# A change to a kernel

A Trainium2 kernel in raw Bass. Each change is traced through the code before it is run; then its result is given, and at the end why.

## The inputs

The reference program's inputs, by name, type and shape:

~~~text
L0_attn_inputs: float32 [32, 256, 128]
L0_attn_Wq: float32 [128, 64]
L0_attn_Wk: float32 [128, 64]
L0_attn_Wg1: float32 [128, 16]
L0_attn_Wg2: float32 [16, 64]
L0_attn_Wv: float32 [128, 128]
L0_attn_Wg: float32 [128, 128]
L0_attn_bg: float32 [128]
L0_attn_Wo: float32 [128, 128]
L0_ffn_router_w: float32 [8, 128]
L0_ffn_w1: float32 [8, 128, 256]
L0_ffn_w2: float32 [8, 256, 128]
~~~

## The kernel

This version passes the check below. Parts that the changes do not touch are left out, as marked.

~~~python
from contextlib import ExitStack
import concourse.bass as bass
from concourse import mybir
ALU = mybir.AluOpType
ACT = mybir.ActivationFunctionType
AX_X = mybir.AxisListType.X
F32 = mybir.dt.float32
F16 = mybir.dt.float16
U32 = mybir.dt.uint32
I32 = mybir.dt.int32
P = 128
TILES = 4
TOK = TILES * P
HEADS, DK, DV = 16, 4, 8
KW = HEADS * DK
SW = HEADS * DK * DV
EXPERTS = 8
FH = 2
GATE_NORM = 16.0
EPS = 1e-5
CQ, CK, CG, CV, CO, CR, CW = 0, 64, 128, 192, 320, 448, 456
PAIRS = [(a, c) for a in range(EXPERTS) for c in range(a + 1, EXPERTS)]
NC = len(PAIRS)
NT = 64
SLOTS = (NT * P + NC * (P - 1)) // P
SPARE = SLOTS - NT
REGION = NT * P + P
WORDS = 131
PA, PB, TOKEN = 128, 129, 130
RING = 10
FIRST_STEP = 3
LENT = 2
LAST_PASS_STEP = 15
GROUPS = 4
GT = NT // GROUPS
GB = GT // TILES
BACK = 4
def gla_moe_kernel(nc, x, Wq, Wk, Wg1, Wg2, Wv, Wg, bg, Wo, router_w, w1, w2, out):
    blocks = x.shape[0] * x.shape[1] // TOK
    assert blocks * TILES == NT
    slots = nc.dram_tensor("slots", [NC * REGION + SPARE * P, WORDS], F32)
    mixed = nc.dram_tensor("mixed", [NT * P, P], F32)
    xb = x.rearrange("(n s) (c p) d -> n c p s d", s=2, p=P)
    ob = out.rearrange("(n s) (c p) d -> n c p s d", s=2, p=P)
    gb = mixed.rearrange("(n s c p) d -> n c p s d", s=2, c=2, p=P)
    with ExitStack() as ctx:
        def sb(name, shape, dt=F32):
            return ctx.enter_context(nc.sbuf_tensor(name, shape, dt))
        def sem(name):
            return ctx.enter_context(nc.semaphore(name))
        def ps(name, shape=(P, 512), dt=F32):
            return ctx.enter_context(nc.psum_tensor(name, list(shape), dt))
        h_ps = [ps(f"h_ps{i}") for i in range(2)]
        y_ps = [ps(f"y_ps{i}") for i in range(2)]
        turn_ps = ps("turn_ps", (P, 1024), F16)
        state_ps = ps("state_ps")
        misc_ps = [ps(f"misc_ps{i}") for i in range(2)]
        logit_ps, route_ps = (h_ps[0], y_ps[0]), h_ps[1]
        xs = sb("xs", [P, NT, P])
        row = sb("row", [P, NT, WORDS])
        xt = [sb(f"xt{b}", [P, 2, TOK], F16) for b in range(blocks)]
        wall_hi, wall_lo = sb("wall_hi", [P, CW], F16), sb("wall_lo", [P, CW], F16)
        w1_hi = [sb(f"w1_hi{f}", [P, EXPERTS * P], F16) for f in range(FH)]
        w1_lo = [sb(f"w1_lo{f}", [P, EXPERTS * P], F16) for f in range(FH)]
        w2_sb = [sb(f"w2_sb{f}", [P, EXPERTS * P]) for f in range(FH)]
        wo = sb("wo", [P, P])
        ident, ident16 = sb("ident", [P, P]), sb("ident16", [P, P], F16)
        tri, decay_sum, same_head = sb("tri", [P, P]), sb("decay_sum", [P, P]), sb("same_head", [P, 2, P])
        ones16, late_half, early_half = sb("ones16", [P, P], F16), sb("late_half", [P, 1]), sb("early_half", [P, 1])
        bg_two, ones_two = sb("bg_two", [2, P], F16), sb("ones_two", [2, P], F16)
        minus_half = sb("minus_half", [P, GT])
        expert_at, row_at, pad_at = sb("expert_at", [1, 2 * P], I32), sb("row_at", [1, P], I32), sb("pad_at", [1, NC], I32)
        place_u = sb("place_u", [P, NT], U32)
        proj = [sb(f"proj{i}", [P, TILES, CR]) for i in range(2)]
        q_dec, k_dec = sb("q_dec", [P, TILES, KW]), sb("k_dec", [P, TILES, KW])
        kg_neg, log_g = sb("kg_neg", [P, TILES, KW]), sb("log_g", [P, TILES, KW])
        e_pos, e_neg = sb("e_pos", [P, TILES, KW]), sb("e_neg", [P, TILES, KW])
        o_var, o_r = sb("o_var", [P, TILES * HEADS]), sb("o_r", [P, TILES * HEADS])
        o_ve, o_ln = sb("o_ve", [P, TILES * HEADS]), sb("o_ln", [P, TILES * HEADS])
        span_dec, past, q_turned = sb("span_dec", [P, 1]), sb("past", [P, 2, P]), sb("q_turned", [P, P])
        kv = [sb(f"kv{i}", [P, SW]) for i in range(4)]
        gate_t = sb("gate_t", [P, TILES, P])
        with ExitStack() as early:
            def eb(name, shape, dt=F32):
                return early.enter_context(nc.sbuf_tensor(name, shape, dt))
            w1_raw = eb("w1_raw", [P, EXPERTS, 256])
            wall = eb("wall", [P, CW])
            wg1_in, wg2_in, router_in = eb("wg1_in", [P, 16]), eb("wg2_in", [16, KW]), eb("router_in", [EXPERTS, P])
            wg1_t, vmean, bg_row = eb("wg1_t", [16, P]), eb("vmean", [P, HEADS]), eb("bg_row", [1, P])
            first_half = eb("first_half", [P, P])
            bg_hi, bg_lo = eb("bg_hi", [1, P], F16), eb("bg_lo", [1, P], F16)
            pad = eb("pad", [P, WORDS])
            stats = [eb(f"stats{i}", [P, GT, 6]) for i in range(2)]
            mean_sum, mean_gap, var_sum, gap_sq, var_all, var_eps = (
                eb(n, [P, GT]) for n in ("mean_sum", "mean_gap", "var_sum", "gap_sq", "var_all", "var_eps"))
            rstd, shift = [eb(f"rstd{i}", [P, GT]) for i in range(2)], [eb(f"shift{i}", [P, GT]) for i in range(2)]
            xn = [eb(f"xn{i}", [P, TILES, P]) for i in range(4)]
            rev, code28, iota_p = eb("rev", [P, EXPERTS]), eb("code28", [P, NC]), eb("iota_p", [P, 1])
            step_a, step_b, full = eb("step_a", [P, NC]), eb("step_b", [P, NC]), eb("full", [NC, NT])
            before, upto = eb("before", [P, P], F16), eb("upto", [NC, 2 * NC], F16)
            token = eb("token", [P, NT], I32)
            logit, hit, hit_w, pick = (eb(n, [P, GT, EXPERTS]) for n in ("logit", "hit", "hit_w", "pick"))
            max1, max2, rank1, rank2, gap, gap_t, first, rank_a, rank_b, code, prod_a, share = (
                eb(n, [P, GT]) for n in ("max1", "max2", "rank1", "rank2", "gap", "gap_t", "first", "rank_a", "rank_b",
                                         "code", "prod_a", "share"))
            is_pair, upto_now = eb("is_pair", [P, GT, NC], F16), eb("upto_now", [P, GT, NC], F16)
            group, seen = eb("group", [P, GB + 1, NC], F16), eb("seen", [P, NC], F16)
            class_at, class_row, class_col = eb("class_at", [P, NC]), eb("class_row", [P, NC]), eb("class_col", [NC, 1])
            count, fills, tiles_of, tiles_row, pad_f = (
                eb("count", [NC, 1]), eb("fills", [NC, NT]), eb("tiles_of", [NC, 1]), eb("tiles_row", [NC, P], F16),
                eb("pad_f", [NC, 1]))
            group_base, place = eb("group_base", [P, GB, NC]), eb("place", [P, GT, NC])
            place_f = eb("place_f", [P, GT])
            ended, skip, took_a, took_b, took_r = (eb(n, [P, NC]) for n in ("ended", "skip", "took_a", "took_b", "took_r"))
            row_sum, expert_f = eb("row_sum", [P, 1]), eb("expert_f", [P, 3])
        slot = [sb(f"slot{i}", [P, WORDS]) for i in range(RING)]
        slot_t = [sb(f"slot_t{i}", [P, 2 * P], F16) for i in range(3)]
        h_act = [sb(f"h_act{i}", [P, 512]) for i in range(3)]
        ya = [sb(f"ya{i}", [P, P]) for i in range(2)]
        mix = [sb(f"mix{i}", [P, 2, P]) for i in range(2)]
        mix_t = [sb(f"mix_t{i}", [P, 2, P]) for i in range(2)]
        silu = [sb(f"silu{i}", [P, 2, P]) for i in range(RING // 2)]
        qs = [sb(f"qs{i}", [P, SW]) for i in range(2)]
        o, o_sq = sb("o", [P, TILES, P]), sb("o_sq", [P, TILES, P])
        o_n, go = sb("o_n", [P, TILES, P]), sb("go", [P, TILES, P])
        gate = [sb(f"gate{i}", [P, TILES, P]) for i in range(2)]
        go_t = sb("go_t", [P, TOK])
        back = [sb(f"back{i}", [P, TILES, P]) for i in range(BACK)]
        x_loaded = [sem(f"x_loaded{b}") for b in range(blocks)]
        w_small, w1_loaded, w2_loaded, pad_stored = sem("w_small"), sem("w1_loaded"), sem("w2_loaded"), sem("pad_stored")
        consts, pad_made, tokens_made, w1_high, w1_split = (
            sem("consts"), sem("pad_made"), sem("tokens_made"), sem("w1_high"), sem("w1_split"))
        wprep, wprep_pe, split_done, bg_split = sem("wprep"), sem("wprep_pe"), sem("split_done"), sem("bg_split")
        bias_ready = sem("bias_ready")
        ln_step, rstd_done, shift_done, hi_done, lo_done = (
            sem("ln_step"), sem("rstd_done"), sem("shift_done"), sem("hi_done"), sem("lo_done"))
        xn_done, stats_done = sem("xn_done"), sem("stats_done")
        xt_turned, xt_done, logits_done = sem("xt_turned"), sem("xt_done"), sem("logits_done")
        route, table, gap_done, gap_t_done = sem("route"), sem("table"), sem("gap_done"), sem("gap_t_done")
        counted, totals_done, tiles_counted, fills_summed, experts_known, experts_turned, table_done, places_done = (
            sem("counted"), sem("totals_done"), sem("tiles_counted"), sem("fills_summed"), sem("experts_known"),
            sem("experts_turned"), sem("table_done"), sem("places_done"))
        pads_known, tokens_kept = sem("pads_known"), sem("tokens_kept")
        sent = [sem(f"sent{b}") for b in range(blocks)]
        proj_done, proj_copied = sem("proj_done"), sem("proj_copied")
        kg_neg_done, kg_exp_done, kg_ln_done, log_g_done = (
            sem("kg_neg_done"), sem("kg_exp_done"), sem("kg_ln_done"), sem("log_g_done"))
        decay_done, e_done, q_done, k_done = sem("decay_done"), sem("e_done"), sem("q_done"), sem("k_done")
        kv_done, state_done = sem("kv_done"), sem("state_done")
        past_summed, past_done, q_turned_done, crossed, cross_added = (
            sem("past_summed"), sem("past_done"), sem("q_turned_done"), sem("crossed"), sem("cross_added"))
        qs_done, o_done, o_sq_done, o_var_done, o_ve_done, o_ln_done, o_r_done = (
            sem("qs_done"), sem("o_done"), sem("o_sq_done"), sem("o_var_done"), sem("o_ve_done"), sem("o_ln_done"),
            sem("o_r_done"))
        gate_t_done, gate_done, o_n_done, go_done = sem("gate_t_done"), sem("gate_done"), sem("o_n_done"), sem("go_done")
        go_turned, go_t_done, wo_done, attn_done = sem("go_turned"), sem("go_t_done"), sem("wo_done"), sem("attn_done")
        slot_loaded = [sem(f"slot_loaded{i}") for i in range(RING)]
        slot_turned, slot_t_done, up_done, gelu_done, down_done = (
            sem("slot_turned"), sem("slot_t_done"), sem("up_done"), sem("gelu_done"), sem("down_done"))
        ya_done, mix_done, mix_t_done, silu_done = sem("ya_done"), sem("mix_done"), sem("mix_t_done"), sem("silu_done")
        mixed_out = [sem(f"mixed_out{i}") for i in range(RING)]
        back_loaded, gated_back, summed, stored = (
            [sem(f"back_loaded{i}") for i in range(BACK)], [sem(f"gated_back{i}") for i in range(BACK)], sem("summed"),
            sem("stored"))
        PROJ_SLOTS = (0, 1, 4, 5)
        STATE_SLOTS = (0, 2, 3, 4)
        PAIRS_OF_SLOTS = (SLOTS + 1) // 2
        STEPS = blocks + 2
        CONSTS = 45
        def wait(eng, s, value):
            if value > 0:
                eng.wait_ge(s, value)
        def units(step, e, ahead):
            u = 8 * (step - FIRST_STEP) + e + ahead
            return u if 0 <= u < SLOTS else None
        def last_pass(step, e):
            def due(b):
                return max(8 * LAST_PASS_STEP + b // 2, 8 * (b + 3))
            return [b for b in range(blocks) if min(due(b), 8 * STEPS - 1) == 8 * step + e]
        def last_of_pair(v):
            return min(2 * v + 2, SLOTS)
        def row_hi(t):
            return row[:, t, 0:P // 2].bitcast(F16)
        def row_lo(t):
            return row[:, t, P // 2:P].bitcast(F16)
        def lent(b):
            return 1 <= b < LENT
        ROUTE = 33
        LAST_UNIT_STEP = FIRST_STEP + (SLOTS + 7) // 8
        block = ctx.enter_context(nc.Block())
        @block.sync
        def _(sp):
            def load_x(b):
                for c in range(2):
                    t = TILES * b + 2 * c
                    sp.dma_start(xs[:, t:t + 2, :], xb[b, c]).then_inc(x_loaded[b], 16)
            load_x(0)
            for dst, src in ((wall[:, CQ:CQ + KW], Wq), (wall[:, CK:CK + KW], Wk), (wall[:, CV:CV + P], Wv),
                             (wall[:, CO:CO + P], Wg), (wg1_in[:, :], Wg1), (wg2_in[:, :], Wg2),
                             (router_in[:, :], router_w), (wo[:, :], Wo),
                             (bg_row[:, :], bg.rearrange("(a n) -> a n", a=1))):
                sp.dma_start(dst, src).then_inc(w_small, 16)
            for b in range(1, blocks):
                load_x(b)
            sp.dma_start(w1_raw[:, :, :], w1.rearrange("e d f -> d e f")).then_inc(w1_loaded, 16)
            for f in range(FH):
                sp.dma_start(w2_sb[f][:, :].rearrange("p (e d) -> p e d", d=P),
                             w2[:, f * P:(f + 1) * P, :].rearrange("e p d -> p e d")).then_inc(w2_loaded, 16)
            sp.wait_ge(bg_split, 2)
            sp.dma_start(bg_two[0:1, :], bg_hi[:, :]).then_inc(bias_ready, 16)
            sp.dma_start(bg_two[1:2, :], bg_lo[:, :]).then_inc(bias_ready, 16)
            sp.wait_ge(pad_made, 2)
            for i in range(SPARE):
                sp.dma_start(slots[NC * REGION + i * P:NC * REGION + (i + 1) * P, :], pad[:, :]).then_inc(pad_stored, 16)
            sp.wait_ge(pads_known, 1)
            for c in range(NC):
                at = sp.value_load(pad_at[0:1, c:c + 1], min_val=0, max_val=NC * REGION - P)
                sp.dma_start(slots[bass.ds(at, P), :], pad[:, :]).then_inc(pad_stored, 16)
            sp.wait_ge(table_done, 1)
            sp.wait_ge(pad_stored, 16 * (SPARE + NC))
            for b in range(blocks):
                sp.wait_ge(sent[b], 16 * TILES)
            for u in range(SLOTS):
                wait(sp, mixed_out[u % RING], 16 * (u // RING))
                at = sp.value_load(row_at[0:1, u:u + 1], min_val=0, max_val=NC * REGION + (SPARE - 1) * P)
                sp.dma_start(slot[u % RING][:, :], slots[bass.ds(at, P), :]).then_inc(slot_loaded[u % RING], 16)
            for i in range(RING):
                sp.wait_ge(mixed_out[i], 16 * ((SLOTS - i + RING - 1) // RING))
            def load_back(b):
                wait(sp, summed, b - BACK + 1)
                for c in range(2):
                    sp.dma_start(back[b % BACK][:, 2 * c:2 * c + 2, :], gb[b, c]).then_inc(back_loaded[b % BACK], 16)
            def store(b):
                sp.wait_ge(summed, b + 1)
                for c in range(2):
                    t = TILES * b + 2 * c
                    sp.dma_start(ob[b, c], xs[:, t:t + 2, :]).then_inc(stored, 16)
            for b in range(blocks + BACK):
                if b >= BACK:
                    store(b - BACK)
                if b < blocks:
                    load_back(b)
            sp.wait_ge(stored, 16 * 2 * blocks)
        def outer(eng, b, i):
            if i == 0:
                wait(eng, k_done, b + 1)
                wait(eng, state_done, 4 * b)
            kk = k_dec[:, i, :].rearrange("p (h a k) -> p h a k", h=HEADS, a=1).broadcast_to([P, HEADS, DV, DK])
            vv = proj[b % 2][:, i, CV:CV + P].rearrange("p (h v a) -> p h v a", h=HEADS, a=1).broadcast_to([P, HEADS, DV, DK])
            eng.tensor_tensor(kv[i][:, :].rearrange("p (h v k) -> p h v k", h=HEADS, v=DV), kk, vv,
                              ALU.mult).then_inc(kv_done, 1)
        def key_decay(eng, b):
            wait(eng, e_done, 3 * b + 3)
            wait(eng, past_summed, b)
            wait(eng, kv_done, 4 * b)
            eng.tensor_tensor(k_dec[:, :, :], proj[b % 2][:, :, CK:CK + KW], e_neg[:, :, :], ALU.mult).then_inc(k_done, 1)
        def query_decay(eng, b):
            wait(eng, qs_done, 4 * b)
            eng.tensor_tensor(q_dec[:, :, :], proj[b % 2][:, :, CQ:CQ + KW], e_pos[:, :, :], ALU.mult).then_inc(q_done, 1)
        def gate_out(eng, m):
            wait(eng, o_n_done, m + 1)
            wait(eng, gate_done, m + 1)
            wait(eng, go_turned, m)
            eng.tensor_tensor(go[:, :, :], o_n[:, :, :], gate[m % 2][:, :, :], ALU.mult).then_inc(go_done, 1)
        def gate_back(eng, b):
            eng.wait_ge(attn_done, b + 1)
            eng.wait_ge(back_loaded[b % BACK], 16 * 2 * (b // BACK + 1))
            eng.tensor_tensor(back[b % BACK][:, :, :], back[b % BACK][:, :, :], row[:, TILES * b:TILES * b + TILES, 0:P],
                              ALU.mult).then_inc(gated_back[b % BACK], 1)
        @block.gpsimd
        def _(pool):
# ... lines 272 to 278 left out
            pool.memset(seen[:, :], 0.0).then_inc(consts, 1)
            pool.iota(class_at[:, :], [[REGION, NC]], base=-1, channel_multiplier=0,
                      allow_small_or_imprecise_dtypes=True).then_inc(consts, 1)
            pool.iota(class_col[:, :], [[0, 1]], base=0, channel_multiplier=REGION,
                      allow_small_or_imprecise_dtypes=True).then_inc(consts, 1)
            pool.iota(rev[:, :], [[-1, EXPERTS]], base=EXPERTS, channel_multiplier=0,
                      allow_small_or_imprecise_dtypes=True).then_inc(consts, 1)
            pool.iota(code28[:, :], [[1, NC]], base=1 - NC, channel_multiplier=0,
                      allow_small_or_imprecise_dtypes=True).then_inc(consts, 1)
            pool.iota(iota_p[:, :], [[0, 1]], base=0, channel_multiplier=1,
                      allow_small_or_imprecise_dtypes=True).then_inc(consts, 1)
            pool.iota(full[:, :], [[P, NT]], base=0, channel_multiplier=0,
                      allow_small_or_imprecise_dtypes=True).then_inc(consts, 1)
            made += 8
            pool.wait_ge(consts, made)
            for m, op, base_, rows, cols, n, fill in (
# ... lines 295 to 298 left out
                    (before, ALU.is_ge, -1, -1, 1, P, 0.0)):
                pool.affine_select(out=m[:, :], in_=m[:, :], compare_op=op, fill=fill, base=base_,
                                   pattern=[[cols, n]], channel_multiplier=rows).then_inc(consts, 1)
                made += 1
            for s, base_ in ((0, 0), (1, -KW)):
                m = same_head[:, s, :]
                pool.affine_select(out=m, in_=m, compare_op=ALU.is_ge, fill=0.0, base=base_,
                                   pattern=[[-DK, HEADS], [0, DV]], channel_multiplier=1).then_inc(consts, 1)
                made += 1
            for half, base_ in ((upto[:, 0:NC], 0), (upto[:, NC:2 * NC], -1)):
                pool.affine_select(out=half, in_=half, compare_op=ALU.is_ge, fill=0.0, base=base_,
                                   pattern=[[1, NC]], channel_multiplier=-1).then_inc(consts, 1)
                made += 1
            for i in range(NC - 1):
                (a0, c0), (a1, c1) = PAIRS[i], PAIRS[i + 1]
                if a1 != a0:
                    pool.memset(step_a[:, i:i + 1], float(P * (a1 - a0))).then_inc(consts, 1)
                    pool.memset(step_b[:, i:i + 1], float(P * (c1 - c0))).then_inc(consts, 1)
                    made += 2
            pool.memset(step_b[:, NC - 1:NC], 0.0).then_inc(consts, 1)
            made += 1
            pool.wait_ge(consts, made)
            for s, base_ in ((0, DK - 1), (1, KW + DK - 1)):
                m = same_head[:, s, :]
                pool.affine_select(out=m, in_=m, compare_op=ALU.is_ge, fill=0.0, base=base_,
                                   pattern=[[DK, HEADS], [0, DV]], channel_multiplier=-1).then_inc(consts, 1)
                made += 1
            assert made == CONSTS, made
            def rstd_of(g):
                wait(pool, ln_step, 6 * g + 6)
                wait(pool, xn_done, GB * (g - 1))
                pool.tensor_tensor(rstd[g % 2][:, :], var_eps[:, :], minus_half[:, :], ALU.pow).then_inc(rstd_done, 1)
            def send(g, first_tile, last_tile):
                pool.wait_ge(places_done, g + 1)
                for t in range(GT * g + first_tile, GT * g + last_tile):
                    pool.indirect_dma_start(slots[:, :], bass.IndirectOffsetOnAxis(place_u[:, t:t + 1], 0), row[:, t, :],
                                            None).then_inc(sent[t // TILES], 16)
            pool.iota(token[:, :], [[TOK, blocks], [P, 2], [2 * P, 2]], base=0, channel_multiplier=1).then_inc(tokens_made, 1)
            rstd_of(0)
            pool.wait_ge(pad_made, 1)
            pool.iota(pad[:, TOKEN:TOKEN + 1].bitcast(I32), [[0, 1]], base=NT * P, channel_multiplier=0).then_inc(pad_made, 1)
            rstd_of(1)
            send(0, 0, GT // 2)
            rstd_of(2)
            send(0, GT // 2, GT)
            send(1, 0, GT // 2)
            rstd_of(3)
            send(1, GT // 2, GT)
            for f in range(FH):
                pool.wait_ge(w1_high, f + 1)
                pool.tensor_tensor(w1_lo[f][:, :].rearrange("p (e n) -> p e n", n=P), w1_raw[:, :, f * P:(f + 1) * P],
                                   w1_hi[f][:, :].rearrange("p (e n) -> p e n", n=P), ALU.subtract).then_inc(w1_split, 1)
            send(2, 0, GT)
            key_decay(pool, 0)
            query_decay(pool, 0)
            for i in range(TILES):
                outer(pool, 0, i)
            send(3, 0, GT)
            def send_back(u):
                wait(pool, silu_done, u // 2 + 1)
                pool.indirect_dma_start(mixed[:, :], bass.IndirectOffsetOnAxis(slot[u % RING][:, TOKEN:TOKEN + 1].bitcast(U32), 0),
                                        silu[u // 2 % (RING // 2)][:, u % 2, :], None, bounds_check=NT * P - 1,
                                        oob_is_err=False).then_inc(mixed_out[u % RING], 16)
            for k in range(STEPS):
                for e in range(8):
                    u = units(k, e, -4)
                    if u is not None:
                        send_back(u)
                    if LENT <= k - 1 < blocks and e < 2:
                        outer(pool, k - 1, 2 + e)
                    if LENT <= k - 1 < blocks and e == 7:
                        gate_out(pool, k - 1)
                    if LENT <= k < blocks and e == 6:
                        key_decay(pool, k)
                        outer(pool, k, 0)
                        query_decay(pool, k)
                    if LENT <= k < blocks and e == 7:
                        outer(pool, k, 1)
                    for b in last_pass(k, e):
                        if b % 2 == 1:
                            gate_back(pool, b)
        @block.scalar
        def _(act):
            def high(b):
                wait(act, xn_done, b + 1)
                act.activation(row[:, TILES * b:TILES * b + TILES, 0:P // 2].bitcast(F16), xn[b % 4][:, :, :],
                               ACT.Copy).then_inc(hi_done, 1)
            def normal(b):
                wait(act, shift_done, b // GB + 1)
                wait(act, lo_done, b - 3)
                for j in range(TILES):
                    t = b % GB * TILES + j
                    i = act.activation(xn[b % 4][:, j, :], xs[:, TILES * b + j, :], ACT.Identity,
                                       bias=shift[b // GB % 2][:, t:t + 1], scale=rstd[b // GB % 2][:, t:t + 1])
                i.then_inc(xn_done, 1)
            def gap_tanh(g):
                act.wait_ge(gap_done, g + 1)
                wait(act, route, ROUTE * (g - 1) + 19)
                act.activation(gap_t[:, :], gap[:, :], ACT.Tanh, scale=0.5).then_inc(gap_t_done, 1)
            def keep_turned(b):
                wait(act, xt_turned, b + 1)
                act.activation(xt[b][:, :, :].rearrange("p c t -> p (c t)"), turn_ps[:, :], ACT.Copy).then_inc(xt_done, 1)
            def copy_proj(n, i):
                wait(act, proj_done, 4 * n + i + 1)
                wait(act, kv_done, 4 * (n - 2) + i + 1)
                if i == 0:
                    wait(act, gate_done, n - 1)
                    wait(act, q_done, n - 1)
                    wait(act, log_g_done, n - 1)
                act.activation(proj[n % 2][:, i, :], misc_ps[i % 2][:, 0:CR], ACT.Copy).then_inc(proj_copied, 1)
            def exponentials(m, b, n):
                act.preload_act_table_set("natural_log_exp_and_others")
                if m is not None:
                    wait(act, o_ve_done, m + 1)
                    wait(act, o_r_done, m)
                    act.activation(o_ln[:, :], o_ve[:, :], ACT.Ln).then_inc(o_ln_done, 1)
                if n is not None:
                    wait(act, kg_neg_done, n + 1)
                    wait(act, kg_ln_done, n)
                    act.activation(kg_neg[:, :, :], kg_neg[:, :, :], ACT.Exp).then_inc(kg_exp_done, 1)
                if b is not None:
                    wait(act, decay_done, b + 1)
                    wait(act, q_done, b)
# ... lines 422 to 425 left out
                    act.activation(span_dec[:, :], misc_ps[0][:, TILES * KW:TILES * KW + 1], ACT.Exp,
                                   scale=1.0 / GATE_NORM).then_inc(e_done, 1)
                if m is not None:
                    wait(act, o_ln_done, m + 1)
                    wait(act, o_n_done, m)
                    act.activation(o_r[:, :], o_ln[:, :], ACT.Exp, scale=-0.5).then_inc(o_r_done, 1)
                if n is not None:
                    wait(act, kg_exp_done, n + 1)
                    act.activation(kg_neg[:, :, :], kg_neg[:, :, :], ACT.Ln, bias=1.0).then_inc(kg_ln_done, 1)
            def gelu(u):
                wait(act, up_done, u + 1)
                wait(act, down_done, u - 2)
                act.activation(h_act[u % 3][:, :], h_ps[u % 2][:, :], ACT.Gelu).then_inc(gelu_done, 1)
            def weigh_first(u):
                wait(act, down_done, u + 1)
                wait(act, mix_done, u - 1)
                act.activation(ya[u % 2][:, :], y_ps[u % 2][:, 0:P], ACT.Copy,
                               scale=slot[u % RING][:, PA:PA + 1]).then_inc(ya_done, 1)
            def silu_tanh(v):
                wait(act, mix_done, last_of_pair(v))
                wait(act, silu_done, v - 1)
                n = last_of_pair(v) - 2 * v
                act.activation(mix_t[v % 2][:, 0:n, :], mix[v % 2][:, 0:n, :], ACT.Tanh, scale=0.5).then_inc(mix_t_done, 1)
            def turned_query(b):
                wait(act, past_summed, b + 1)
                wait(act, crossed, b)
                act.activation(q_turned[:, :], misc_ps[1][:, P:2 * P], ACT.Copy).then_inc(q_turned_done, 1)
            def step(k):
                for e in range(8):
                    if units(k, e, 0) is not None:
                        gelu(units(k, e, 0))
                    if units(k, e, -1) is not None:
                        weigh_first(units(k, e, -1))
                    u = units(k, e, -2)
                    if u is not None and (u % 2 == 1 or u == SLOTS - 1):
                        silu_tanh(u // 2)
                    if 1 <= k <= blocks and e == 0:
                        turned_query(k - 1)
                    if 1 <= k <= blocks and e == 6:
# ... lines 465 to 467 left out
                        wait(act, o_var_done, m)
                        act.activation(o_sq[:, :, :], o[:, :, :], ACT.Square).then_inc(o_sq_done, 1)
                    if 2 <= k <= blocks + 1:
                        m = k - 2
                        if e == 2:
                            wait(act, go_turned, m + 1)
                            wait(act, wo_done, m)
                            act.activation(go_t[:, :], misc_ps[0][:, :], ACT.Copy).then_inc(go_t_done, 1)
                        if e == 6:
                            wait(act, wo_done, m + 1)
# ... lines 478 to 488 left out
                    if e == 6 and k <= blocks:
                        exponentials(k - 1 if k >= 1 else None, k if k < blocks else None, k + 1 if k + 1 < blocks else None)
            for b in range(blocks + 1):
                if b < blocks:
# ... lines 493 to 505 left out
                if b == 15:
                    exponentials(None, None, 0)
            for k in range(STEPS):
                step(k)
        @block.vector
        def _(dve):
            def split_small():
                dve.wait_ge(w_small, 16 * 9)
                dve.tensor_reduce(vmean[:, :], wall[:, CV:CV + P].rearrange("p (h v) -> p h v", v=DV), AX_X,
                                  ALU.add).then_inc(wprep, 1)
                dve.tensor_scalar(wall[:, CK:CK + KW], wall[:, CK:CK + KW], DK ** -0.5, None, ALU.mult).then_inc(wprep, 1)
                dve.tensor_copy(bg_hi[:, :], bg_row[:, :]).then_inc(bg_split, 1)
                dve.wait_ge(consts, CONSTS)
# ... lines 519 to 536 left out
            def stats_of(b):
                dve.wait_ge(x_loaded[b], 16 * 2)
                for j in range(TILES):
                    i = dve.bn_stats(stats[b // GB % 2][:, b % GB * TILES + j, :], xs[:, TILES * b + j, :])
                i.then_inc(stats_done, 1)
# ... lines 542 to 556 left out
            def shift_of(g):
                wait(dve, rstd_done, g + 1)
                wait(dve, xn_done, GB * (g - 1))
                dve.scalar_tensor_tensor(out=shift[g % 2][:, :], in0=mean_sum[:, :], scalar=-0.5, in1=rstd[g % 2][:, :],
                                         op0=ALU.mult, op1=ALU.mult).then_inc(shift_done, 1)
            def low(b):
                wait(dve, hi_done, b + 1)
                dve.tensor_tensor(row[:, TILES * b:TILES * b + TILES, P // 2:P].bitcast(F16), xn[b % 4][:, :, :],
                                  row[:, TILES * b:TILES * b + TILES, 0:P // 2].bitcast(F16), ALU.subtract).then_inc(lo_done, 1)
            def negative_abs(n):
                wait(dve, proj_copied, 4 * n + 4)
                wait(dve, log_g_done, n)
                kg = proj[n % 2][:, :, CG:CG + KW]
                dve.scalar_tensor_tensor(out=kg_neg[:, :, :], in0=kg, scalar=-1.0, in1=kg, op0=ALU.mult,
                                         op1=ALU.min).then_inc(kg_neg_done, 1)
            def over(t, n):
                return t.rearrange("p (t a) -> p t a", a=1).broadcast_to([P, GT, n])
# ... lines 574 to 649 left out
            def slot_table():
# ... lines 651 to 653 left out
                dve.tensor_tensor(pad_f[:, :], count[:, :], class_col[:, :], ALU.add).then_inc(table, 1)
                dve.tensor_scalar(fills[:, :], full[:, :], count[:, 0:1], None, ALU.is_lt).then_inc(table, 1)
                dve.wait_ge(table, 3)
                dve.tensor_reduce(tiles_of[:, :], fills[:, :], AX_X, ALU.add).then_inc(table, 1)
# ... lines 658 to 660 left out
                dve.tensor_copy(pad_at[:, :], route_ps[0:1, 0:NC]).then_inc(pads_known, 1)
                dve.tensor_scalar(ended[:, :], route_ps[:, 64:64 + NC], iota_p[:, 0:1], None, ALU.is_le).then_inc(table, 1)
                dve.tensor_scalar(skip[:, :], route_ps[:, 64 + NC:64 + 2 * NC], float(P), float(REGION), ALU.mult,
                                  ALU.add).then_inc(table, 1)
                dve.wait_ge(table, 6)
# ... lines 666 to 680 left out
                dve.tensor_copy(expert_at[0:1, 0:P], route_ps[0:1, P:2 * P])
                dve.tensor_scalar(expert_at[0:1, P:2 * P], route_ps[0:1, 2 * P:3 * P], float(P), None,
                                  ALU.add).then_inc(table_done, 1)
            def log_gate(b):
                wait(dve, kg_ln_done, b + 1)
                wait(dve, decay_done, b)
                dve.scalar_tensor_tensor(out=log_g[:, :, :], in0=proj[b % 2][:, :, CG:CG + KW], scalar=0.0,
                                         in1=kg_neg[:, :, :], op0=ALU.min, op1=ALU.subtract).then_inc(log_g_done, 1)
            def past_of(b):
                wait(dve, past_summed, b + 1)
                wait(dve, q_turned_done, b + 1)
                wait(dve, e_done, 3 * b + 3)
                wait(dve, crossed, b)
                dve.scalar_tensor_tensor(out=past[:, :, :], in0=misc_ps[1][:, 0:P].rearrange("p (a d) -> p a d", a=1).broadcast_to([P, 2, P]),
                                         scalar=span_dec[:, 0:1], in1=same_head[:, :, :],
                                         op0=ALU.mult, op1=ALU.mult).then_inc(past_done, 1)
            def add_cross(b):
                wait(dve, crossed, b + 1)
                wait(dve, o_done, 4 * b + 4)
                dve.tensor_tensor(o[:, 2:TILES, :], o[:, 2:TILES, :],
                                  misc_ps[1][:, 0:2 * P].rearrange("p (s d) -> p s d", s=2), ALU.add).then_inc(cross_added, 1)
            def read_state(b, i):
                wait(dve, o_done, 4 * b + i - 1)
                wait(dve, state_done, 4 * b + i + 1)
                wait(dve, q_done, b + 1)
                qq = q_dec[:, i, :].rearrange("p (h a k) -> p h a k", h=HEADS, a=1).broadcast_to([P, HEADS, DV, DK])
                dve.tensor_tensor(qs[i % 2][:, :].rearrange("p (h v k) -> p h v k", h=HEADS, v=DV),
                                  state_ps[:, :].rearrange("p (h v k) -> p h v k", h=HEADS, v=DV), qq,
                                  ALU.mult).then_inc(qs_done, 1)
            def sum_keys(b, i):
                wait(dve, qs_done, 4 * b + i + 1)
                if i == 0:
                    wait(dve, o_n_done, b)
                dve.tensor_reduce(o[:, i, :].rearrange("p (h v) -> p h v", h=HEADS),
                                  qs[i % 2][:, :].rearrange("p (h v k) -> p h v k", h=HEADS, v=DV), AX_X,
                                  ALU.add).then_inc(o_done, 1)
            def head_var(b):
                wait(dve, o_sq_done, b + 1)
                wait(dve, o_ln_done, b)
                dve.tensor_reduce(o_var[:, :], o_sq[:, :, :].rearrange("p t (h v) -> p (t h) v", v=DV), AX_X,
                                  ALU.add).then_inc(o_var_done, 1)
                wait(dve, o_var_done, b + 1)
                dve.tensor_scalar(o_ve[:, :], o_var[:, :], 16.0 / DV, 16.0 * EPS, ALU.mult,
                                  ALU.add).then_inc(o_ve_done, 1)
            def gate_silu(b):
                wait(dve, gate_t_done, b + 1)
                wait(dve, go_done, b - 1)
                dve.scalar_tensor_tensor(out=gate[b % 2][:, :, :], in0=gate_t[:, :, :], scalar=1.0, in1=proj[b % 2][:, :, CO:CO + P],
                                         op0=ALU.add, op1=ALU.mult).then_inc(gate_done, 1)
            def gated(b):
                wait(dve, o_r_done, b + 1)
                wait(dve, go_done, b)
                dve.tensor_tensor(o_n[:, :, :].rearrange("p t (h v) -> p (t h) v", v=DV),
                                  o[:, :, :].rearrange("p t (h v) -> p (t h) v", v=DV),
                                  o_r[:, :].rearrange("p (h a) -> p h a", a=1).broadcast_to([P, TILES * HEADS, DV]),
                                  ALU.mult).then_inc(o_n_done, 1)
            def add_back(b):
                if b % 2 == 0:
                    gate_back(dve, b)
                dve.wait_ge(gated_back[b % BACK], b // BACK + 1)
                tiles = slice(TILES * b, TILES * b + TILES)
                dve.tensor_tensor(xs[:, tiles, :], xs[:, tiles, :], back[b % BACK][:, :, :], ALU.add).then_inc(summed, 1)
            def keep_slot(u):
                wait(dve, slot_turned, u + 1)
                wait(dve, up_done, u - 2)
                dve.tensor_copy(slot_t[u % 3][:, :], turn_ps[:, 0:2 * P]).then_inc(slot_t_done, 1)
            def add_second(u):
                v = u // 2
                wait(dve, ya_done, u + 1)
                wait(dve, silu_done, v - 1)
                dve.scalar_tensor_tensor(out=mix[v % 2][:, u % 2, :], in0=y_ps[u % 2][:, P:2 * P],
                                         scalar=slot[u % RING][:, PB:PB + 1], in1=ya[u % 2][:, :], op0=ALU.mult,
                                         op1=ALU.add).then_inc(mix_done, 1)
            def silu_of(v):
                wait(dve, mix_t_done, v + 1)
                n = last_of_pair(v) - 2 * v
                for u in range(2 * v, 2 * v + n):
                    wait(dve, mixed_out[u % RING], 16 * (u // RING))
                dve.scalar_tensor_tensor(out=silu[v % (RING // 2)][:, 0:n, :], in0=mix_t[v % 2][:, 0:n, :], scalar=1.0,
                                         in1=mix[v % 2][:, 0:n, :], op0=ALU.add, op1=ALU.mult).then_inc(silu_done, 1)
            dve.memset(pad[:, :], 0.0).then_inc(pad_made, 1)
            for b in range(GB):
                stats_of(b)
                if b == 1:
                    split_small()
            spread(0)
            shift_of(0)
            for b in range(blocks):
                g = b // GB
                if b % GB == 0 and g >= 1:
                    spread(g)
                    shift_of(g)
                low(b)
                if b + GB < blocks:
                    stats_of(b + GB)
                if b == 3:
                    dve.wait_ge(tokens_made, 1)
                    dve.tensor_copy(row[:, :, TOKEN:TOKEN + 1].bitcast(I32).rearrange("p t a -> p (t a)"),
                                    token[:, :]).then_inc(tokens_kept, 1)
                if b == 14:
                    negative_abs(0)
                if b % GB == 0 and g >= 1:
                    top_two(g - 1)
                if b % GB == 1 and g >= 1:
                    places(g - 1)
# ... lines 786 to 790 left out
            for k in range(STEPS):
                for e in range(8):
                    if units(k, e, 2) is not None:
                        keep_slot(units(k, e, 2))
                    if units(k, e, -1) is not None:
                        add_second(units(k, e, -1))
                    u = units(k, e, -3)
                    if u is not None and (u % 2 == 1 or u == SLOTS - 1):
                        silu_of(u // 2)
                    if 1 <= k and k + 1 < blocks and e == 6:
# ... lines 801 to 830 left out
        def _(pe):
# ... lines 832 to 837 left out
            def three(dst, a_hi, a_lo, b_hi, b_lo, stop=True):
                pe.matmul(dst, a_hi, b_hi, start=True, stop=False)
                pe.matmul(dst, a_hi, b_lo, start=False, stop=False)
                return pe.matmul(dst, a_lo, b_hi, start=False, stop=stop)
            def turn_x(b):
                wait(pe, lo_done, b + 1)
                wait(pe, xt_done, b)
                for c, part in enumerate((row_hi, row_lo)):
                    for j in range(TILES):
                        i = pe.transpose(turn_ps[:, c * TOK + j * P:c * TOK + (j + 1) * P], part(TILES * b + j), ident16[:, :])
                i.then_inc(xt_turned, 1)
            def logits(b):
                wait(pe, xt_done, b + 1)
                wait(pe, route, ROUTE * (b // GB - 2) + 6)
                for j in range(TILES):
                    c, t = slice(j * P, (j + 1) * P), TILES * b + j
                    i = three(logit_ps[b // GB % 2][:, t % GT * EXPERTS:(t % GT + 1) * EXPERTS], xt[b][:, 0, c], xt[b][:, 1, c], wall_hi[:, CR:CW],
                              wall_lo[:, CR:CW])
                i.then_inc(logits_done, 1)
            def project(n, i):
# ... lines 858 to 870 left out
                dst = misc_ps[i % 2]
                three(dst[:, 0:CR], xt[n][:, 0, c], xt[n][:, 1, c], wall_hi[:, 0:CR], wall_lo[:, 0:CR], stop=False)
                pe.matmul(dst[:, CO:CO + P], ones_two[:, :], bg_two[:, :], start=False, stop=True).then_inc(proj_done, 1)
            def count_group(g):
                wait(pe, route, ROUTE * g + 27)
                pe.matmul(route_ps[:, 0:NC], before[:, :], group[:, GB, :], start=True, stop=False)
                pe.matmul(route_ps[:, 0:NC], ones16[:, :], seen[:, :], start=False, stop=True).then_inc(counted, 1)
            def tile_table():
                pe.wait_ge(route, ROUTE * (GROUPS - 1) + 29)
                pe.matmul(route_ps[0:NC, 32:33], seen[:, :], ones16[:, 0:1], start=True, stop=True).then_inc(totals_done, 1)
                pe.wait_ge(tiles_counted, 1)
                pe.matmul(route_ps[0:1, 0:NC], pad_f[:, :], ident[0:NC, 0:NC], start=True, stop=True)
                pe.matmul(route_ps[:, 64:64 + 2 * NC], tiles_row[:, :], upto[:, :], start=True, stop=True).then_inc(fills_summed, 1)
                pe.wait_ge(experts_known, 1)
                for i in range(3):
                    m = pe.matmul(route_ps[0:1, (1 + i) * P:(2 + i) * P], expert_f[:, i:i + 1], ident[:, :], start=True, stop=True)
                m.then_inc(experts_turned, 1)
            def states(b, i):
                wait(pe, kv_done, 4 * b + i + 1)
                wait(pe, qs_done, 4 * b + i)
                pe.matmul(state_ps[:, :], tri[:, :], kv[i][:, :], start=True, stop=True).then_inc(state_done, 1)
            def decay(b):
# ... lines 893 to 899 left out
                for s in range(2):
                    dst = misc_ps[0][s * KW:(s + 1) * KW, TILES * KW:TILES * KW + 1]
                    pe.matmul(dst, log_g[:, s, :], late_half[:, :], start=True, stop=False)
                    i = pe.matmul(dst, log_g[:, 2 + s, :], early_half[:, :], start=False, stop=True)
                i.then_inc(decay_done, 1)
            def past_sums(b):
                wait(pe, k_done, b + 1)
                wait(pe, q_done, b + 1)
                if b >= 2:
                    wait(pe, attn_done, b - 1)
                elif b + 1 < blocks:
                    wait(pe, proj_copied, 4 * (b + 1) + 4)
                for s in range(2):
                    pe.matmul(misc_ps[1][s * KW:(s + 1) * KW, 0:P], k_dec[:, s, :], proj[b % 2][:, s, CV:CV + P],
                              start=True, stop=True)
                pe.transpose(misc_ps[1][:, P:2 * P], q_dec[:, 2:TILES, :].rearrange("p t k -> p (t k)"), ident[:, :]).then_inc(past_summed, 1)
            def cross(b):
                wait(pe, past_done, b + 1)
                wait(pe, q_turned_done, b + 1)
                if b + 2 < blocks:
                    wait(pe, proj_copied, 4 * (b + 2) + 2)
                pe.matmul(misc_ps[1][:, 0:2 * P], q_turned[:, :], past[:, :, :].rearrange("p s d -> p (s d)"), start=True,
                          stop=True).then_inc(crossed, 1)
            def turn_slot(u):
                wait(pe, slot_loaded[u % RING], 16 * (u // RING + 1))
                wait(pe, slot_t_done, u)
                for c in range(2):
                    i = pe.transpose(turn_ps[:, c * P:(c + 1) * P], slot[u % RING][:, c * P // 2:(c + 1) * P // 2].bitcast(F16),
                                     ident16[:, :])
                i.then_inc(slot_turned, 1)
            experts = {}
            def read_experts(u):
                experts[u] = [pe.value_load(expert_at[0:1, i * P + u:i * P + u + 1], min_val=0, max_val=P * (EXPERTS - 1))
                              for i in range(2)]
            def up(u):
                wait(pe, slot_t_done, u + 1)
                wait(pe, gelu_done, u - 1)
                xh, xl = slot_t[u % 3][:, 0:P], slot_t[u % 3][:, P:2 * P]
                for i in range(2):
                    for f in range(FH):
                        w = bass.ds(experts[u][i], P)
                        dst = h_ps[u % 2][:, (2 * i + f) * P:(2 * i + f + 1) * P]
                        pe.matmul(dst, w1_hi[f][:, w], xh, start=True, stop=False)
                        pe.matmul(dst, w1_hi[f][:, w], xl, start=False, stop=False)
                        m = pe.matmul(dst, w1_lo[f][:, w], xh, start=False, stop=True)
                m.then_inc(up_done, 1)
            def down(u):
                wait(pe, gelu_done, u + 1)
                wait(pe, mix_done, u - 1)
                for i in range(2):
                    for f in range(FH):
                        m = pe.matmul(y_ps[u % 2][:, i * P:(i + 1) * P], h_act[u % 3][:, (2 * i + f) * P:(2 * i + f + 1) * P],
                                      w2_sb[f][:, bass.ds(experts[u][i], P)], start=(f == 0), stop=(f == FH - 1))
                m.then_inc(down_done, 1)
            def step(k):
                for e in range(8):
                    if k == FIRST_STEP - 1 and e == 6:
                        pe.wait_ge(table_done, 1)
                        pe.wait_ge(w1_split, 2)
                        pe.wait_ge(w2_loaded, 16 * FH)
                    if units(k, e, 2) is not None:
                        turn_slot(units(k, e, 2))
                        read_experts(units(k, e, 2))
                    if units(k, e, 0) is not None:
                        up(units(k, e, 0))
                    if units(k, e, -1) is not None:
                        down(units(k, e, -1))
                    if 1 <= k <= blocks and e == 0:
# ... lines 968 to 974 left out
                    if 2 <= k <= blocks + 1:
                        m = k - 2
                        if e == 2:
# ... lines 978 to 983 left out
                            for j in range(TILES):
                                i = pe.transpose(misc_ps[0][:, j * P:(j + 1) * P], go[:, j, :], ident[:, :])
                            i.then_inc(go_turned, 1)
                        if e == 6:
# ... lines 988 to 1017 left out
_INS = ['L0_attn_inputs', 'L0_attn_Wq', 'L0_attn_Wk', 'L0_attn_Wg1', 'L0_attn_Wg2', 'L0_attn_Wv', 'L0_attn_Wg',
        'L0_attn_bg', 'L0_attn_Wo', 'L0_ffn_router_w', 'L0_ffn_w1', 'L0_ffn_w2']
_OUTS = [((32, 256, 128), 'float32')]
def kernel(**inputs):
# ... lines 1022 to 1027 left out
    for name in _INS:
        a = _np.ascontiguousarray(inputs[name])
        arrays[f"in_{name}_dram"] = a
        args.append(nc.dram_tensor(f"in_{name}_dram", a.shape, _mybir.dt.from_np(a.dtype), kind="ExternalInput").ap())
    for i, (shape, dtype) in enumerate(_OUTS):
        dt = _mybir.dt.from_np(_np.dtype(dtype))
        args.append(nc.dram_tensor(f"out_{i}_dram", shape, dt, kind="ExternalOutput").ap())
# ... lines 1035 to 1039 left out
~~~

## The check

Each version is built for the chip and then run in the instruction-level simulator with its race detector on. The run must end, and the outputs must be finite and agree with the reference within bounds. A version can fail by a data race, a semaphore race, a deadlock, NaN or inf, wrong values, a read of memory that it has not written, or a refusal by the build. The simulator fills memory that was never written with NaN and refuses most reads of bytes that still belong to an earlier tile. The race detector takes semaphore waits and drains, with what follows from them, as order. Queue order serves between TensorE's matmuls and transposes, except in the row-tile case below; on another engine it does not order a compute instruction's write after an earlier compute instruction's read, whatever the distance. It also counts as data races, when nothing orders them, two engines on one PSUM bank and 32-partition quadrant, reads included; two matmuls from different row tiles of one tiling mode into one bank and quadrant; and two Pool instructions in which different Q7 cores both read or both write the same 16 partitions, the cores being counted from each operand's start partition. A wait on an engine's compute instruction covers its earlier compute instructions. Most reads of SBUF or PSUM bytes last written under another tensor's name are refused, padding included.

## Change 1, to the kernel above

~~~diff
--- before.py
+++ after.py
@@ -28,6 +28,7 @@
 WORDS = 131
 PA, PB, TOKEN = 128, 129, 130
 RING = 10
+PADS = NC + RING + 4
 FIRST_STEP = 3
 LENT = 2
 LAST_PASS_STEP = 15
@@ -39,10 +40,10 @@
     blocks = x.shape[0] * x.shape[1] // TOK
     assert blocks * TILES == NT
     slots = nc.dram_tensor("slots", [NC * REGION + SPARE * P, WORDS], F32)
-    mixed = nc.dram_tensor("mixed", [NT * P, P], F32)
+    mixed = nc.dram_tensor("mixed", [NT * P + PADS * P, P], F32)
     xb = x.rearrange("(n s) (c p) d -> n c p s d", s=2, p=P)
     ob = out.rearrange("(n s) (c p) d -> n c p s d", s=2, p=P)
-    gb = mixed.rearrange("(n s c p) d -> n c p s d", s=2, c=2, p=P)
+    gb = mixed[0:NT * P, :].rearrange("(n s c p) d -> n c p s d", s=2, c=2, p=P)
     with ExitStack() as ctx:
         def sb(name, shape, dt=F32):
             return ctx.enter_context(nc.sbuf_tensor(name, shape, dt))
@@ -89,7 +90,6 @@
             wg1_t, vmean, bg_row = eb("wg1_t", [16, P]), eb("vmean", [P, HEADS]), eb("bg_row", [1, P])
             first_half = eb("first_half", [P, P])
             bg_hi, bg_lo = eb("bg_hi", [1, P], F16), eb("bg_lo", [1, P], F16)
-            pad = eb("pad", [P, WORDS])
             stats = [eb(f"stats{i}", [P, GT, 6]) for i in range(2)]
             mean_sum, mean_gap, var_sum, gap_sq, var_all, var_eps = (
                 eb(n, [P, GT]) for n in ("mean_sum", "mean_gap", "var_sum", "gap_sq", "var_all", "var_eps"))
@@ -113,18 +113,19 @@
             place_f = eb("place_f", [P, GT])
             ended, skip, took_a, took_b, took_r = (eb(n, [P, NC]) for n in ("ended", "skip", "took_a", "took_b", "took_r"))
             row_sum, expert_f = eb("row_sum", [P, 1]), eb("expert_f", [P, 3])
-        slot = [sb(f"slot{i}", [P, WORDS]) for i in range(RING)]
+            pad = eb("pad", [P, PADS, WORDS])
+        qs = [sb(f"qs{i}", [P, SW]) for i in range(2)]
+        o, o_sq = sb("o", [P, TILES, P]), sb("o_sq", [P, TILES, P])
+        gate = [sb(f"gate{i}", [P, TILES, P]) for i in range(2)]
+        o_n, go = sb("o_n", [P, TILES, P]), sb("go", [P, TILES, P])
+        go_t = sb("go_t", [P, TOK])
+        silu = [sb(f"silu{i}", [P, 2, P]) for i in range(RING // 2)]
         slot_t = [sb(f"slot_t{i}", [P, 2 * P], F16) for i in range(3)]
         h_act = [sb(f"h_act{i}", [P, 512]) for i in range(3)]
         ya = [sb(f"ya{i}", [P, P]) for i in range(2)]
         mix = [sb(f"mix{i}", [P, 2, P]) for i in range(2)]
         mix_t = [sb(f"mix_t{i}", [P, 2, P]) for i in range(2)]
-        silu = [sb(f"silu{i}", [P, 2, P]) for i in range(RING // 2)]
-        qs = [sb(f"qs{i}", [P, SW]) for i in range(2)]
-        o, o_sq = sb("o", [P, TILES, P]), sb("o_sq", [P, TILES, P])
-        o_n, go = sb("o_n", [P, TILES, P]), sb("go", [P, TILES, P])
-        gate = [sb(f"gate{i}", [P, TILES, P]) for i in range(2)]
-        go_t = sb("go_t", [P, TOK])
+        slot = [sb(f"slot{i}", [P, WORDS]) for i in range(RING)]
         back = [sb(f"back{i}", [P, TILES, P]) for i in range(BACK)]
         x_loaded = [sem(f"x_loaded{b}") for b in range(blocks)]
         w_small, w1_loaded, w2_loaded, pad_stored = sem("w_small"), sem("w1_loaded"), sem("w2_loaded"), sem("pad_stored")
@@ -211,11 +212,11 @@
             sp.dma_start(bg_two[1:2, :], bg_lo[:, :]).then_inc(bias_ready, 16)
             sp.wait_ge(pad_made, 2)
             for i in range(SPARE):
-                sp.dma_start(slots[NC * REGION + i * P:NC * REGION + (i + 1) * P, :], pad[:, :]).then_inc(pad_stored, 16)
+                sp.dma_start(slots[NC * REGION + i * P:NC * REGION + (i + 1) * P, :], pad[:, NC + i % (PADS - NC), :]).then_inc(pad_stored, 16)
             sp.wait_ge(pads_known, 1)
             for c in range(NC):
                 at = sp.value_load(pad_at[0:1, c:c + 1], min_val=0, max_val=NC * REGION - P)
-                sp.dma_start(slots[bass.ds(at, P), :], pad[:, :]).then_inc(pad_stored, 16)
+                sp.dma_start(slots[bass.ds(at, P), :], pad[:, c, :]).then_inc(pad_stored, 16)
             sp.wait_ge(table_done, 1)
             sp.wait_ge(pad_stored, 16 * (SPARE + NC))
             for b in range(blocks):
@@ -336,7 +337,8 @@
             pool.iota(token[:, :], [[TOK, blocks], [P, 2], [2 * P, 2]], base=0, channel_multiplier=1).then_inc(tokens_made, 1)
             rstd_of(0)
             pool.wait_ge(pad_made, 1)
-            pool.iota(pad[:, TOKEN:TOKEN + 1].bitcast(I32), [[0, 1]], base=NT * P, channel_multiplier=0).then_inc(pad_made, 1)
+            pool.iota(pad[:, :, TOKEN:TOKEN + 1].bitcast(I32).rearrange("p j a -> p (j a)"), [[P, PADS]], base=NT * P,
+                      channel_multiplier=1).then_inc(pad_made, 1)
             rstd_of(1)
             send(0, 0, GT // 2)
             rstd_of(2)
@@ -357,8 +359,7 @@
             def send_back(u):
                 wait(pool, silu_done, u // 2 + 1)
                 pool.indirect_dma_start(mixed[:, :], bass.IndirectOffsetOnAxis(slot[u % RING][:, TOKEN:TOKEN + 1].bitcast(U32), 0),
-                                        silu[u // 2 % (RING // 2)][:, u % 2, :], None, bounds_check=NT * P - 1,
-                                        oob_is_err=False).then_inc(mixed_out[u % RING], 16)
+                                        silu[u // 2 % (RING // 2)][:, u % 2, :], None).then_inc(mixed_out[u % RING], 16)
             for k in range(STEPS):
                 for e in range(8):
                     u = units(k, e, -4)
@@ -758,7 +759,7 @@
                     wait(dve, mixed_out[u % RING], 16 * (u // RING))
                 dve.scalar_tensor_tensor(out=silu[v % (RING // 2)][:, 0:n, :], in0=mix_t[v % 2][:, 0:n, :], scalar=1.0,
                                          in1=mix[v % 2][:, 0:n, :], op0=ALU.add, op1=ALU.mult).then_inc(silu_done, 1)
-            dve.memset(pad[:, :], 0.0).then_inc(pad_made, 1)
+            dve.memset(pad[:, :, :], 0.0).then_inc(pad_made, 1)
             for b in range(GB):
                 stats_of(b)
                 if b == 1:
~~~

### Trace

1. The hunks, in order.
   - `PADS = NC + RING + 4` = 28+10+4 = 42.
   - `mixed` grows to NT*P+42*P = 13568 rows, and `gb` views rows 0..8191 only.
   - `pad` becomes [P,42,131] and moves to the end of the early stack.
   - The late buffers are reordered: qs, o, o_sq, gate, o_n, go, go_t, silu, slot_t, h_act, ya, mix, mix_t, slot, back.
   - Spare stores read pad NC+i%14, and class stores read pad c.
   - The pad iota writes 42 distinct columns of row numbers.
   - `send_back` loses `bounds_check` and `oob_is_err`.
   - The DVE memset covers the 3-D pad.

2. Space in bytes per partition.
   - Persistent: xs 32768, row 33536, xt 32768, wall_hi/lo 1824, w1_hi/lo 8192, w2 8192, wo 512, identities 768, tri/decay_sum/same_head 2048, ones16 and halves 264, bg_two/ones_two 512, minus_half 64, the three address rows 1648, place_u 256, proj 14336, q_dec/k_dec 2048, kg_neg/log_g 2048, e_pos/e_neg 2048, o_var to o_ln 1024, span/past/q_turned 1540, kv 8192, gate_t 2048. Sum 156636.
   - Early: 32388 up to and including expert_f, then pad 42*131*4 = 22008, giving 54396.
   - Late: 49784, so early sets the peak.
   - Total 211032. Rounding each tensor up to 32 bytes adds about 490, giving roughly 211520. The limit after the 16 KiB scratch is 212992, as the Trainium skill's SBUF page counts it. It fits with about 1.4 KB left.

3. Row numbers. The iota has pattern `[[P, PADS]]`, base 8192 and channel multiplier 1, so pad j on partition p holds 8192+128j+p. The first is 8192 and the last 8192+41*128+127 = 13567, against 13568 rows in `mixed`. Dropping the bounds check leaves no index out of range. The output view has unit last axis and stride 131, the same merge as the token copy into `row[:, :, TOKEN:TOKEN+1]`. It is an int32 SBUF operand on Pool, which is legal. Its Pool neighbours are rstd_of(0) and rstd_of(1), all starting at partition 0, so each core keeps its own 16 partitions.

4. Does every byte of pad have a writer before it is read? `dve.memset(pad[:, :, :], 0.0)` writes all 42 copies and raises pad_made to 1. Pool waits for 1, writes the token columns and raises it to 2. SP waits for 2 before the first store. Indices: spare i=0 uses 28, i=13 uses 41, i=14 uses 28, i=26 uses 40; classes use 0..27. All lie below 42.

5. Could two rows of one scatter name the same destination? A class tile holds distinct tokens followed by consecutive rows of pad c. The store starts at class base plus count, so with count 130 the second tile has tokens in rows 0..1 and pad rows p=0..125. All are distinct. A spare tile takes p=0..127 of one pad. No duplicate arises.

6. Two scatters in flight may now write the same dummy rows of `mixed`, which the bounds check used to drop. SLOTS = 11748//128 = 91 and SPARE = 27. The 128 pad rows of class c reach into at most its last used tile plus an unused one, so pad c appears in one scatter only. The printed maximum of row_at, NC*REGION+26*P, fits consecutive spare tiles; the row_at formula itself is partly left out. Spare tiles i and i+14 share a pad, and their units are u and u+14. Taking u=64 and 78: `silu_of(37)` covers units 74 and 75 and waits mixed_out[4] >= 16*7 = 112, which is the completion of send 64. `silu_of(39)`, for 78 and 79, follows on DVE, and `send_back(78)` waits silu_done >= 40. For the last reachable repeat, 90 against 76, silu_of(43) covers 86 and 87 and waits mixed_out[6] >= 128, the completion of 76; send 90 waits silu_done 46. A distance of 14 exceeds the ring of 10, so every repeated write is ordered after the earlier completion. Different pads never share rows.

7. Reads of `mixed`. SP waits on all ten mixed_out semaphores before load_back, and `gb` covers only token rows, each sent once. Unwritten dummy rows are never read.

8. Overlays, offsets from the start of the early stack.
   - qs 0..4096 and o, o_sq to 8192 lie on w1_raw. Its last printed reader is Pool's w1_lo subtract. Pool runs outer(0,i) after it and raises kv_done; PE's `states` waits kv_done; `read_state` waits state_done before writing qs. A wait on Pool covers its earlier subtract, and that subtract waited w1_high. This closes for DVE, then for ACT's o_sq through o_done.
   - gate 8192..12288 lies on wall through first_half. Pool-side constants are covered by `dve.wait_ge(consts, CONSTS)`. gate_silu waits gate_t_done from ACT, behind projections. The exact PE waits on wprep are in omitted lines.

9. o_n 12288..14336 covers the end of first_half, bg_hi/bg_lo, stats, the means and variances, rstd, shift0 and half of shift1. Pool's rstd_of(3) precedes outer(0), and ACT's normal() reads precede o_r_done, on which `gated` waits. The bias DMAs reading bg_hi raise bias_ready; PE's wait on it is left out. go and go_t follow o_n_done and go_turned, after the xn readers `high` and `low`.

10. silu 18432..23552 and slot_t to 25088 overlay before, upto, token and logit. keep_slot(0) waits slot_turned; PE got there through slot_loaded, and SP waited table_done and pad_stored first. That chain covers earlier DVE reads, and PE's table matmuls precede the transpose. Does h_act 25088..31232 strike `group` or `seen` while PE still reads them? `gelu` waits up_done, later in PE's order, so no. ya and the start of mix, to 32388, fall behind down_done.

11. The enlarged pad occupies 32388..54396, beneath mix, mix_t, slot and back. All four are written only after `sp.wait_ge(pad_stored, 16 * (SPARE + NC))`: slot by SP's own loads, mix and mix_t through slot_loaded to down_done to ya_done, back after the mixed_out drains. SP raises pad_stored 55 times by 16 = 880, matching the wait. No read meets bytes renamed too early.

12. Deadlock: no wait was added or removed, and no new edge exists. Values: spare and class pads keep zero inputs and zero weights, so rows outside the tokens receive finite zeros.

13. Weighing: no printed line yields a fault. The riskiest new access is the reuse of a spare pad's dummy rows by units 14 apart, closed by `wait(dve, mixed_out[u % RING], 16 * (u // RING))` ahead of silu_done. Remaining doubt lies in the 1.4 KB of space and in the omitted preparation waits under gate and o_n. The forecast is a pass.

Verdict before the run: it passes the check (chance of passing: 86 in 100).

### Result

The version passed the check. It also gave the right result on a Trainium2 chip.

## Why change 1 passed

A near version failed with a data race:

~~~text
RaceCondition: Single-core race (core 0)
WRITE(o) without proper synchronization with prior op READ(pad) that updates pad_stored to 240, but this WRITE only waited on pad_stored >= 0. The prior op is SDMA packets on HWDGE queue of SP (qSPDynamicHW) engines 0,1,2,3,4,5,6,7,8,9,10,11,12,13,14,15 (#60 on engine 0).
Prior Instruction I-114 :  SP DMACopy out=[dt.float32@slots_set+30752512:[[131, 128], [1, 131]]] in=[dt.float32@pad_set+3668:[[5502, 128], [1, 131]]] queue=qSPDynamicHW mode=Copy oob_is_err=True cce_op=AluOpType.bypass single_packet=False ant_dge_precooked=True  update:S[pad_stored]+=16
[cut]
~~~

From that version to this one:

~~~diff
--- before.py
+++ after.py
@@ -91,5 +91,4 @@
             first_half = eb("first_half", [P, P])
             bg_hi, bg_lo = eb("bg_hi", [1, P], F16), eb("bg_lo", [1, P], F16)
-            pad = eb("pad", [P, PADS, WORDS])
             stats = [eb(f"stats{i}", [P, GT, 6]) for i in range(2)]
             mean_sum, mean_gap, var_sum, gap_sq, var_all, var_eps = (
@@ -115,5 +114,11 @@
             ended, skip, took_a, took_b, took_r = (eb(n, [P, NC]) for n in ("ended", "skip", "took_a", "took_b", "took_r"))
             row_sum, expert_f = eb("row_sum", [P, 1]), eb("expert_f", [P, 3])
-        slot = [sb(f"slot{i}", [P, WORDS]) for i in range(RING)]
+            pad = eb("pad", [P, PADS, WORDS])
+        qs = [sb(f"qs{i}", [P, SW]) for i in range(2)]
+        o, o_sq = sb("o", [P, TILES, P]), sb("o_sq", [P, TILES, P])
+        gate = [sb(f"gate{i}", [P, TILES, P]) for i in range(2)]
+        o_n, go = sb("o_n", [P, TILES, P]), sb("go", [P, TILES, P])
+        go_t = sb("go_t", [P, TOK])
+        silu = [sb(f"silu{i}", [P, 2, P]) for i in range(RING // 2)]
         slot_t = [sb(f"slot_t{i}", [P, 2 * P], F16) for i in range(3)]
         h_act = [sb(f"h_act{i}", [P, 512]) for i in range(3)]
@@ -121,10 +126,5 @@
         mix = [sb(f"mix{i}", [P, 2, P]) for i in range(2)]
         mix_t = [sb(f"mix_t{i}", [P, 2, P]) for i in range(2)]
-        silu = [sb(f"silu{i}", [P, 2, P]) for i in range(RING // 2)]
-        qs = [sb(f"qs{i}", [P, SW]) for i in range(2)]
-        o, o_sq = sb("o", [P, TILES, P]), sb("o_sq", [P, TILES, P])
-        o_n, go = sb("o_n", [P, TILES, P]), sb("go", [P, TILES, P])
-        gate = [sb(f"gate{i}", [P, TILES, P]) for i in range(2)]
-        go_t = sb("go_t", [P, TOK])
+        slot = [sb(f"slot{i}", [P, WORDS]) for i in range(RING)]
         back = [sb(f"back{i}", [P, TILES, P]) for i in range(BACK)]
         x_loaded = [sem(f"x_loaded{b}") for b in range(blocks)]
~~~

The change multiplies `pad` to 42 blocks of 131 words and late buffers reuse its bytes, which SP's `slots` stores read without any compute engine waiting for them directly. That is the place most easily broken.

The near version had `pad` ahead of `stats`, at 12960..34968 of the early stack by the declared sizes, so `o` at 27256..29304 lay inside it. The message ties WRITE(o) to the SP read at `pad_set+3668`. 3668 is 28*131, and 240 is 15*16, so it is spare store i=14. The write of `o` had waited on pad_stored only for 0, because `sum_keys` waits `qs_done` and `o_n_done`, neither of which covers those DMAs.

In this version `pad` stands last, at 32388..54396, and the attention buffers come first, ending at 18432. Only `mix`, `mix_t`, `slot` and `back` reach it. SP loads `slot` after `sp.wait_ge(pad_stored, 16 * (SPARE + NC))`. `mix` follows through `slot_loaded`, `down_done` and `ya_done`, `mix_t` through `mix_done`, and `back` through the `mixed_out` waits. That a DMA's data is certain only at its full semaphore count is stated by the Trainium skill's DMA page; that this overlay needs the wait comes from the message.

The trace in hindsight. Step 11 decided it, naming the overlay and the pad_stored wait; the near run confirms this is the risk. Step 6 also holds on recount: units 14 apart are ordered by the `mixed_out` waits, and 64 and 78 give 112. The total of 211032 bytes recounts. Steps 8 and 9 rested partly on omitted PE, `project` and preparation waits; the result settles these overlays and the space margin for this build. The row_at formula of step 6 is left out too, and the pass supports it only for the data run.

To carry over. When a buffer in a reused stack grows or moves, list by byte offset which later tensors land on it, and check that the first write of each is ordered after the full completion count of the DMAs that read it.
